# Six routed groups instead of five in the second attention stage, with a shorter opening sequence in the sorted-experts stage

A Trainium2 kernel in raw Bass, reviewed for correctness before it was run.

## The reference

~~~python
import numpy as np
import jax
import jax.numpy as jnp
def _softmax(x, axis=-1):
    return jax.nn.softmax(x, axis=axis)
def _gelu(x):
    return jax.nn.gelu(x, approximate=True)
def _silu(x):
    return jax.nn.silu(x)
def _sigmoid(x):
    return jax.nn.sigmoid(x)
def _layernorm(x, axis=-1, eps=1e-05):
    m = jnp.mean(x, axis=axis, keepdims=True)
    v = jnp.var(x, axis=axis, keepdims=True)
    return (x - m) / jnp.sqrt(v + eps)
def _scatter_add(tgt, idx, src, axis=0):
    return tgt.at[idx].add(src)
def _segment_sum(src, seg, n):
    return jax.ops.segment_sum(src, seg, n)
kernel_name = 'mk_xattn_ffn_d2_seqx_r8_e1818b'
def setup_inputs(seed: int=0):
    np.random.seed(seed)
    _w = jnp.asarray
    def _rec_inputs():
        import jax
        import jax.numpy as jnp
        _rk = jax.random.key(seed)
        x = -0.0002928 + 1 * jax.random.normal(jax.random.fold_in(_rk, 1), (64, 64, 128), jnp.float32)
        _lenS = 64 - jax.random.randint(jax.random.fold_in(_rk, 7), (64,), 0, max(1, 64 // 4) + 1, jnp.int32)
        _lenS2 = 64 - jax.random.randint(jax.random.fold_in(_rk, 8), (64,), 0, max(1, 64 // 4) + 1, jnp.int32)
        _ctx_2048P = jax.random.normal(jax.random.fold_in(_rk, 11), (64, 16, 256), jnp.float32)
        _ctx_2048c = jax.random.dirichlet(jax.random.fold_in(_rk, 511), 0.3 * jnp.ones((16,), jnp.float32), (64, 64))
        _ctx_2048t = jnp.einsum('bsk,bkd->bsd', _ctx_2048c, _ctx_2048P)
        _ctx_2048t = _ctx_2048t * jax.lax.rsqrt(jnp.mean(jnp.square(_ctx_2048t)) + 1e-12) * 0.953939
        ctx_2048 = -0.000514642 + 1.00011 * (_ctx_2048t + 0.3 * jax.random.normal(jax.random.fold_in(_rk, 611), (64, 64, 256), jnp.float32))
        return (x, ctx_2048)
    x, ctx_2048 = _rec_inputs()
    def _L0_xattn_setup():
        import jax, jax.numpy as jnp
        import numpy as np
        NUM_HEADS = 16
        key = jax.random.key(seed)
        ks = jax.random.split(key, 5)
        dim = 128
        B, N, N_c = (4, 128, 32)
        x = jax.random.normal(ks[0], (B, N, dim), dtype=jnp.float32)
        context = jax.random.normal(ks[1], (B, N_c, 2 * dim), dtype=jnp.float32)
        w_qkv = jax.random.normal(ks[2], (3 * dim, dim), dtype=jnp.float32) * 0.02
        w_proj = jax.random.normal(ks[3], (dim, dim), dtype=jnp.float32) * 0.02
        b_proj = jax.random.normal(ks[4], (dim,), dtype=jnp.float32) * 0.02
        return {'x': x, 'context': context, 'w_qkv': w_qkv, 'w_proj': w_proj, 'b_proj': b_proj}
    _L0_xattn_all = _L0_xattn_setup()
    _L0_xattn_in = {k: v for k, v in _L0_xattn_all.items() if k in ('w_qkv', 'w_proj', 'b_proj')}
    del _L0_xattn_all
    def _L0_ffn_setup():
        import jax, jax.numpy as jnp
        import numpy as np
        B, S, H, E, I, MAX_K, A_HID = (2, 256, 128, 8, 336, 6, 50)
        key = jax.random.key(seed)
        ks = jax.random.split(key, 10)
        sc = 0.02
        return {'hidden_states': jax.random.normal(ks[0], (B, S, H), dtype=jnp.float32), 'router_w': jax.random.normal(ks[1], (E, H), dtype=jnp.float32) * sc, 'actor_w1': jax.random.normal(ks[2], (A_HID, H), dtype=jnp.float32) * sc, 'actor_b1': jnp.zeros((A_HID,), dtype=jnp.float32), 'actor_w2': jax.random.normal(ks[3], (MAX_K, A_HID), dtype=jnp.float32) * sc, 'actor_b2': jnp.zeros((MAX_K,), dtype=jnp.float32), 'gate_w': jax.random.normal(ks[4], (E, I, H), dtype=jnp.float32) * sc, 'up_w': jax.random.normal(ks[5], (E, I, H), dtype=jnp.float32) * sc, 'down_w': jax.random.normal(ks[6], (E, H, I), dtype=jnp.float32) * sc}
    _L0_ffn_all = _L0_ffn_setup()
    _L0_ffn_in = {k: v for k, v in _L0_ffn_all.items() if k in ('router_w', 'actor_w1', 'actor_b1', 'actor_w2', 'actor_b2', 'gate_w', 'up_w', 'down_w')}
    del _L0_ffn_all
    def _L1_xattn_setup():
        import jax, jax.numpy as jnp
        import numpy as np
        B, N, DIM = (8, 512, 128)
        M, CTX = (32, 256)
        HEADS, DH = (16, 64)
        INNER = HEADS * DH
        EPS = 1e-06
        def _split_heads(t):
            b, n, _ = t.shape
            return t.reshape(b, n, HEADS, DH).transpose(0, 2, 1, 3)
        key = jax.random.key(seed)
        ks = jax.random.split(key, 6)
        x = jax.random.normal(ks[0], (B, N, DIM), dtype=jnp.float32)
        context = jax.random.normal(ks[1], (B, M, CTX), dtype=jnp.float32)
        Wq = jax.random.normal(ks[2], (DIM, INNER), dtype=jnp.float32) / np.sqrt(DIM)
        Wkv = jax.random.normal(ks[3], (CTX, 2 * INNER), dtype=jnp.float32) / np.sqrt(CTX)
        null_kv = jax.random.normal(ks[4], (2, DH), dtype=jnp.float32) / np.sqrt(2.0)
        Wout = jax.random.normal(ks[5], (INNER, DIM), dtype=jnp.float32) / np.sqrt(INNER)
        ln_scale = jnp.ones((DIM,), dtype=jnp.float32)
        ln_bias = jnp.zeros((DIM,), dtype=jnp.float32)
        return {'x': x, 'context': context, 'Wq': Wq, 'Wkv': Wkv, 'null_kv': null_kv, 'Wout': Wout, 'ln_scale': ln_scale, 'ln_bias': ln_bias}
    _L1_xattn_all = _L1_xattn_setup()
    _L1_xattn_in = {k: v for k, v in _L1_xattn_all.items() if k in ('Wq', 'Wkv', 'null_kv', 'Wout', 'ln_scale', 'ln_bias')}
    del _L1_xattn_all
    def _L1_ffn_setup():
        import jax, jax.numpy as jnp
        import numpy as np
        D, H, O, E, TOPK = (128, 512, 128, 8, 2)
        B, S = (4, 128)
        key = jax.random.key(seed)
        ks = jax.random.split(key, 12)
        std = 0.02
        return {'hidden_states': jax.random.normal(ks[0], (B, S, D), dtype=jnp.float32), 'norm_weight': jnp.ones((D,), dtype=jnp.float32), 'router_w': jax.random.normal(ks[1], (E, D), dtype=jnp.float32) * std, 'sw1': jax.random.normal(ks[2], (D, H), dtype=jnp.float32) * (1.0 / np.sqrt(D)), 'sb1': jnp.zeros((H,), dtype=jnp.float32), 'sw2': jax.random.normal(ks[3], (H, O), dtype=jnp.float32) * (1.0 / np.sqrt(H)), 'sb2': jnp.zeros((O,), dtype=jnp.float32), 'ew1': jax.random.normal(ks[4], (E, D, H), dtype=jnp.float32) * (1.0 / np.sqrt(D)), 'eb1': jnp.zeros((E, H), dtype=jnp.float32), 'ew2': jax.random.normal(ks[5], (E, H, O), dtype=jnp.float32) * (1.0 / np.sqrt(H)), 'eb2': jnp.zeros((E, O), dtype=jnp.float32)}
    _L1_ffn_all = _L1_ffn_setup()
    _L1_ffn_in = {k: v for k, v in _L1_ffn_all.items() if k in ('norm_weight', 'router_w', 'sw1', 'sb1', 'sw2', 'sb2', 'ew1', 'eb1', 'ew2', 'eb2')}
    del _L1_ffn_all
    return {'x': x, 'ctx_2048': ctx_2048, 'L0_xattn_w_qkv': _L0_xattn_in['w_qkv'], 'L0_xattn_w_proj': _L0_xattn_in['w_proj'], 'L0_xattn_b_proj': _L0_xattn_in['b_proj'], 'L0_ffn_router_w': _L0_ffn_in['router_w'], 'L0_ffn_actor_w1': _L0_ffn_in['actor_w1'], 'L0_ffn_actor_b1': _L0_ffn_in['actor_b1'], 'L0_ffn_actor_w2': _L0_ffn_in['actor_w2'], 'L0_ffn_actor_b2': _L0_ffn_in['actor_b2'], 'L0_ffn_gate_w': _L0_ffn_in['gate_w'], 'L0_ffn_up_w': _L0_ffn_in['up_w'], 'L0_ffn_down_w': _L0_ffn_in['down_w'], 'L1_xattn_Wq': _L1_xattn_in['Wq'], 'L1_xattn_Wkv': _L1_xattn_in['Wkv'], 'L1_xattn_null_kv': _L1_xattn_in['null_kv'], 'L1_xattn_Wout': _L1_xattn_in['Wout'], 'L1_xattn_ln_scale': _L1_xattn_in['ln_scale'], 'L1_xattn_ln_bias': _L1_xattn_in['ln_bias'], 'L1_ffn_norm_weight': _L1_ffn_in['norm_weight'], 'L1_ffn_router_w': _L1_ffn_in['router_w'], 'L1_ffn_sw1': _L1_ffn_in['sw1'], 'L1_ffn_sb1': _L1_ffn_in['sb1'], 'L1_ffn_sw2': _L1_ffn_in['sw2'], 'L1_ffn_sb2': _L1_ffn_in['sb2'], 'L1_ffn_ew1': _L1_ffn_in['ew1'], 'L1_ffn_eb1': _L1_ffn_in['eb1'], 'L1_ffn_ew2': _L1_ffn_in['ew2'], 'L1_ffn_eb2': _L1_ffn_in['eb2']}
def reference(x, ctx_2048, L0_xattn_w_qkv, L0_xattn_w_proj, L0_xattn_b_proj, L0_ffn_router_w, L0_ffn_actor_w1, L0_ffn_actor_b1, L0_ffn_actor_w2, L0_ffn_actor_b2, L0_ffn_gate_w, L0_ffn_up_w, L0_ffn_down_w, L1_xattn_Wq, L1_xattn_Wkv, L1_xattn_null_kv, L1_xattn_Wout, L1_xattn_ln_scale, L1_xattn_ln_bias, L1_ffn_norm_weight, L1_ffn_router_w, L1_ffn_sw1, L1_ffn_sb1, L1_ffn_sw2, L1_ffn_sb2, L1_ffn_ew1, L1_ffn_eb1, L1_ffn_ew2, L1_ffn_eb2):
    import jax
    import jax.numpy as jnp
    def _L0_xattn_ref(x, context, w_qkv, w_proj, b_proj):
        import jax, jax.numpy as jnp
        import numpy as np
        NUM_HEADS = 16
        B, N, C = x.shape
        H = NUM_HEADS
        D = C // H
        scale = D ** (-0.5)
        qkv = (x @ w_qkv.T).reshape(B, N, 3, H, D).transpose(2, 0, 3, 1, 4)
        q, k, v = (qkv[0], qkv[1], qkv[2])
        N_c = context.shape[1]
        kv = context.reshape(B, N_c, 2, H, D).transpose(2, 0, 3, 1, 4)
        extra_k, extra_v = (kv[0], kv[1])
        k = jnp.concatenate([extra_k, k], axis=2)
        v = jnp.concatenate([extra_v, v], axis=2)
        dtype = q.dtype
        attn = jnp.einsum('bhnd,bhmd->bhnm', q * scale, k).astype(jnp.float32)
        attn = jax.nn.softmax(attn, axis=-1).astype(dtype)
        out = jnp.einsum('bhnm,bhmd->bhnd', attn, v)
        out = out.transpose(0, 2, 1, 3).reshape(B, N, C)
        return out @ w_proj.T + b_proj
    def _L0_ffn_ref(hidden_states, router_w, actor_w1, actor_b1, actor_w2, actor_b2, gate_w, up_w, down_w):
        import jax, jax.numpy as jnp
        import numpy as np
        B, S, H, E, I, MAX_K, A_HID = (2, 256, 128, 8, 336, 6, 50)
        probs = jax.nn.softmax(jnp.einsum('bsh,eh->bse', hidden_states, router_w).astype(jnp.float32), axis=-1)
        a_h = jax.nn.gelu(jnp.einsum('bsh,ah->bsa', hidden_states, actor_w1) + actor_b1)
        actor_logits = jnp.clip(jnp.einsum('bsa,ka->bsk', a_h, actor_w2) + actor_b2, -30.0, 30.0)
        sampled_k = jnp.argmax(actor_logits, axis=-1) + 1
        order = jnp.argsort(-probs, axis=-1)
        rank = jnp.argsort(order, axis=-1)
        mask = rank < sampled_k[..., None]
        scores = jnp.where(mask, probs, 0.0).astype(hidden_states.dtype)
        out = jnp.zeros_like(hidden_states)
        for e in range(E):
            g = jnp.einsum('bsh,ih->bsi', hidden_states, gate_w[e])
            u = jnp.einsum('bsh,ih->bsi', hidden_states, up_w[e])
            y = jnp.einsum('bsi,hi->bsh', jax.nn.silu(g) * u, down_w[e])
            out = out + scores[..., e:e + 1] * y
        return out
    def _L1_xattn_ref(x, context, Wq, Wkv, null_kv, Wout, ln_scale, ln_bias):
        import jax, jax.numpy as jnp
        import numpy as np
        B, N, DIM = (8, 512, 128)
        M, CTX = (32, 256)
        HEADS, DH = (16, 64)
        INNER = HEADS * DH
        EPS = 1e-06
        def _split_heads(t):
            b, n, _ = t.shape
            return t.reshape(b, n, HEADS, DH).transpose(0, 2, 1, 3)
        scale = DH ** (-0.5)
        b = x.shape[0]
        q = _split_heads(jnp.einsum('bnd,df->bnf', x, Wq))
        kv = jnp.einsum('bmc,cf->bmf', context, Wkv)
        k, v = jnp.split(kv, 2, axis=-1)
        k, v = (_split_heads(k), _split_heads(v))
        nk = jnp.broadcast_to(null_kv[0], (b, HEADS, 1, DH))
        nv = jnp.broadcast_to(null_kv[1], (b, HEADS, 1, DH))
        k = jnp.concatenate((nk, k), axis=-2)
        v = jnp.concatenate((nv, v), axis=-2)
        q = q * scale
        sim = jnp.einsum('bhid,bhjd->bhij', q, k)
        attn = jax.nn.softmax(sim, axis=-1)
        out = jnp.einsum('bhij,bhjd->bhid', attn, v)
        out = out.transpose(0, 2, 1, 3).reshape(b, -1, INNER)
        out = jnp.einsum('bnf,fd->bnd', out, Wout)
        mu = jnp.mean(out, axis=-1, keepdims=True)
        var = jnp.var(out, axis=-1, keepdims=True)
        out = (out - mu) * jax.lax.rsqrt(var + EPS) * ln_scale + ln_bias
        return out
    def _L1_ffn_ref(hidden_states, norm_weight, router_w, sw1, sb1, sw2, sb2, ew1, eb1, ew2, eb2):
        import jax, jax.numpy as jnp
        import numpy as np
        D, H, O, E, TOPK = (128, 512, 128, 8, 2)
        B, S = (4, 128)
        b, s, d = hidden_states.shape
        var = jnp.mean(jnp.square(hidden_states), axis=-1, keepdims=True)
        normed = hidden_states * jax.lax.rsqrt(var + 1e-08) * norm_weight
        shared = jnp.maximum(normed @ sw1 + sb1, 0.0) @ sw2 + sb2
        flat = normed.reshape(-1, d)
        T = flat.shape[0]
        probs = jax.nn.sigmoid(flat @ router_w.T)
        scores, idx = jax.lax.top_k(probs, TOPK)
        w = scores / (jnp.sum(scores, axis=-1, keepdims=True) + 1e-06)
        comb = jnp.zeros((T, E), dtype=flat.dtype)
        comb = comb.at[jnp.arange(T)[:, None], idx].add(w)
        h = jnp.maximum(jnp.einsum('td,edh->teh', flat, ew1) + eb1[None, :, :], 0.0)
        eo = jnp.einsum('teh,eho->teo', h, ew2) + eb2[None, :, :]
        routed = jnp.einsum('teo,te->to', eo, comb)
        return shared + routed.reshape(b, s, -1)
    x = x + _L0_xattn_ref(_layernorm(x, axis=-1), ctx_2048, L0_xattn_w_qkv, L0_xattn_w_proj, L0_xattn_b_proj)
    x = x + _L0_ffn_ref(_layernorm(x, axis=-1), L0_ffn_router_w, L0_ffn_actor_w1, L0_ffn_actor_b1, L0_ffn_actor_w2, L0_ffn_actor_b2, L0_ffn_gate_w, L0_ffn_up_w, L0_ffn_down_w)
    x = x + _L1_xattn_ref(_layernorm(x, axis=-1), ctx_2048, L1_xattn_Wq, L1_xattn_Wkv, L1_xattn_null_kv, L1_xattn_Wout, L1_xattn_ln_scale, L1_xattn_ln_bias)
    x = x + _L1_ffn_ref(_layernorm(x, axis=-1), L1_ffn_norm_weight, L1_ffn_router_w, L1_ffn_sw1, L1_ffn_sb1, L1_ffn_sw2, L1_ffn_sb2, L1_ffn_ew1, L1_ffn_eb1, L1_ffn_ew2, L1_ffn_eb2)
    return x
_drawn_inputs = setup_inputs
def setup_inputs(seed=0):
    import zlib
    import numpy as np
    out = dict(_drawn_inputs(seed))
    spreads = {'L0_ffn_actor_b1': (0.0, 0.8),
     'L0_ffn_actor_b2': (0.0, 0.8),
     'L1_xattn_ln_scale': (1.0, 0.2),
     'L1_xattn_ln_bias': (0.0, 0.1),
     'L1_ffn_norm_weight': (1.0, 0.2),
     'L1_ffn_sb1': (0.0, 0.1),
     'L1_ffn_sb2': (0.0, 0.1),
     'L1_ffn_eb1': (0.0, 0.293),
     'L1_ffn_eb2': (0.0, 0.1)}
    factors = {'L0_ffn_router_w': 4.497,
     'L0_ffn_actor_w1': 8.0,
     'L0_ffn_actor_w2': 8.0,
     'L0_ffn_gate_w': 4.051,
     'L0_ffn_up_w': 4.065,
     'L0_ffn_down_w': 3.869}
    for name, (base, spread) in spreads.items():
        noise = np.random.default_rng([zlib.crc32(name.encode()), seed]).standard_normal(out[name].shape)
        drawn = base * np.exp(spread * noise) if base else spread * noise
        out[name] = jnp.asarray(drawn.astype(out[name].dtype))
    for name, factor in factors.items():
        out[name] = (out[name] * factor).astype(out[name].dtype)
    return out
~~~

## The kernel before

This version passed the check below.

Parts that the change does not touch are left out, as marked.

~~~python
from contextlib import ExitStack, contextmanager
from itertools import product
import numpy as np
import concourse.bass as bass
from concourse import mybir
F32 = mybir.dt.float32
F32R = mybir.dt.float32r
ALU = mybir.AluOpType
ACT = mybir.ActivationFunctionType
AX = mybir.AxisListType
P = 128
B, N, C = 64, 64, 128
UNITS = B * N // P
GROUP = 4
GROUPS = UNITS // GROUP
ROUTED = 5
COLS = GROUP * P
H = 16
PAIRS = H // 2
D0, D1 = 8, 64
KEYS0 = 2 * N
FOUR = 4
BAND = FOUR * D0
E = 8
HIDDEN0 = 336
CHUNKS = E * HIDDEN0 // P
WHOLE = HIDDEN0 // P
REST = HIDDEN0 - WHOLE * P
MIXED_AFTER = (0, 2, 4, 5, 7)
LN_EPS = 1e-5
ROW = C + 2
REGION = B * N
TILE = 512
TILES = 2 * B * N // TILE + E - 1
def chunk_plan():
    plan, mixed = [], []
    for m in range(len(MIXED_AFTER)):
        parts, at = [], m * P
        while at < (m + 1) * P:
            e, first = at // REST, at % REST
            count = min(REST - first, (m + 1) * P - at)
            parts.append((e, WHOLE * P + first, count))
            at += count
        mixed.append(parts)
    for e in range(E):
        plan += [[(e, i * P, P)] for i in range(WHOLE)]
        if e in MIXED_AFTER:
            plan.append(mixed[MIXED_AFTER.index(e)])
    return plan
class Earlier:
    def __init__(self):
        self.sems, self.held = [], ExitStack()
    def clear(self, eng, part=0, parts=1):
        for s in self.sems[part::parts]:
            eng.sem_clear(s)
    def replace(self, sems, held):
        self.held.close()
        self.sems, self.held = sems, held
@contextmanager
def stage(nc, earlier):
    with ExitStack() as ctx:
        taken, held = [], ExitStack()
        ctx.sem = lambda name: taken.append(held.enter_context(nc.semaphore(name))) or taken[-1]
        with ExitStack() as blocks:
            ctx.block = lambda: blocks.enter_context(nc.Block())
            yield ctx
        earlier.replace(taken, held)
# ... lines 68 to 82 left out
def finish_stats(nc, ctx, tag, stats, mean, rstd, rms):
    var = ctx.enter_context(nc.sbuf_tensor(f"{tag}_var", [P, UNITS], F32))
    tmp = ctx.enter_context(nc.sbuf_tensor(f"{tag}_tmp", [P, 2, UNITS], F32))
    root = ctx.enter_context(nc.sbuf_tensor(f"{tag}_root", [P, UNITS], F32))
# ... lines 87 to 117 left out
class ExpertWeights:
    PIECE = CHUNKS * P * 3 // 8
    SLOTS = 4
    def __init__(self, nc, ctx, a):
        def split(name, shape):
            return [ctx.enter_context(nc.sbuf_tensor(f"b_{name}_{n}", shape, F32R)) for n in ("hi", "lo")]
# ... lines 124 to 126 left out
        self.rw = ctx.enter_context(nc.sbuf_tensor("b_rw", [P, 2, E], F32R))
# ... lines 128 to 136 left out
def attention0(nc, earlier, x, stats, ident, headmask, x_in, w_qkvT, w_projT, b_proj, ctx_kT, ctx_v, consts,
               rows, coming):
    with stage(nc, earlier) as ctx:
        def sb(name, shape, dt=F32):
            return ctx.enter_context(nc.sbuf_tensor("a_" + name, shape, dt))
        def ps(name, shape):
            return ctx.enter_context(nc.psum_tensor("a_" + name, shape, F32))
# ... lines 144 to 196 left out
        DEPTH = 4
        AFTER = 4
# ... lines 199 to 486 left out
class Tally:
    AHEAD = 8
# ... lines 489 to 494 left out
class Routing:
    def __init__(self, nc, ctx):
        def sb(name, shape, dt=F32):
            return ctx.enter_context(nc.sbuf_tensor("route_" + name, shape, dt))
# ... lines 499 to 506 left out
class SplitWeights:
    def __init__(self, nc, ctx, tag, jobs, nth, raw=None, slots=3):
        self.jobs, self.slots, self.nth = jobs, slots, nth
        widest = max(src.shape[1] for _, _, src in jobs)
        self.raw = (ctx.enter_context(nc.sbuf_tensor(f"{tag}_raw", [P, self.slots, widest], F32)) if raw is None
# ... lines 512 to 546 left out
def experts(nc, earlier, x, stats, ident, a, gates, held, coming):
    tag = "b_"
    S = CHUNKS
    PLAN = chunk_plan()
    MATS = 2
    ZG, ZU = 3, 2
    LAG = 4
    HF, HS = 3, 7
    WS = 4
    AH = 50
    KMAX = 6
    TOTAL = GROUPS * S
    START = 26
    READ = S + LAG
    FINISH = READ + 5
    hook = dict(norm=-26, xT=-21, x_lo=-20, router=-17, hidden=-16, soft=-16, exp=-15, ranks=(-14, -13, -12, -11),
                logits=-12, choose=(-10, -9, -8), scT=-5)
    gate_tiles = []
    tile_of, last_use = [], {}
# ... lines 566 to 573 left out
    with stage(nc, earlier) as ctx:
        def sb(name, shape, dt=F32):
            return ctx.enter_context(nc.sbuf_tensor(tag + name, shape, dt))
        def ps(name, shape):
            return ctx.enter_context(nc.psum_tensor(tag + name, shape, F32))
# ... lines 579 to 613 left out
        xn_done, xT_ps_done, xhi_done, xlo_done = (tally(n) for n in ("xn", "xT_ps", "xhi", "xlo"))
        router_done, summed, max_done, soft_done = (tally(n) for n in ("router", "summed", "max", "soft"))
        hidden_done, gelu_done, logits_done, al_done = (tally(n) for n in ("hidden", "gelu", "logits", "al"))
        exp_done, scored, scT_ps_done, scT_done = (tally(n) for n in ("exp", "scored", "scT_ps", "scT"))
        r_step = sem("r_step")
# ... lines 619 to 749 left out
        def _(pe):
# ... lines 751 to 774 left out
            for n in ticks:
                g = due(n, hook["xT"])
                if g is not None:
# ... lines 778 to 781 left out
                    m.then_inc(xT_ps_done.sem, 1)
                g = due(n, hook["router"])
                if g is not None:
                    pe.wait_ge(xlo_done.sem, xlo_done.at(g + 1))
# ... lines 786 to 797 left out
                if g is not None:
# ... lines 799 to 804 left out
                    m.then_inc(fin_ps_done.sem, 1)
                g = due(n, hook["logits"])
                if g is not None:
                    pe.wait_ge(loaded, 16 * len(small))
# ... lines 809 to 827 left out
        def _(dve):
# ... lines 829 to 854 left out
            def ranks(g, n):
# ... lines 856 to 868 left out
                if n == 3:
                    link(dve.tensor_reduce(rank[:, :, :], gt[:, :, :, :], AX.X, ALU.add))
            def choose(g, n):
                if n == 0:
                    dve.wait_ge(logits_done.sem, logits_done.at(g + 1))
# ... lines 874 to 904 left out
            for n in ticks:
# ... lines 906 to 922 left out
                for k, offset in enumerate(hook["ranks"]):
                    g = due(n, offset)
                    if g is not None:
                        ranks(g, k)
                for k, offset in enumerate(hook["choose"]):
                    g = due(n, offset)
                    if g is not None:
                        choose(g, k)
                g = due(n, FINISH + 4)
                if g is not None:
# ... lines 933 to 935 left out
class Norms:
    FIRST_PART = UNITS - GROUP
    def __init__(self, nc, ctx):
        def sb(name, shape):
            return ctx.enter_context(nc.sbuf_tensor("norms_" + name, shape, F32))
# ... lines 941 to 965 left out
class ProjectionWeights:
    PIECE = 256
    def __init__(self, nc, ctx, a, raw):
        def split(name, shape):
            return [ctx.enter_context(nc.sbuf_tensor(f"c_{name}_{n}", shape, F32R)) for n in ("hi", "lo")]
# ... lines 971 to 980 left out
def attention1(nc, earlier, x, stats, ident, a, route, dest_rows, held, norms):
    with stage(nc, earlier) as ctx:
        def sb(name, shape, dt=F32):
            return ctx.enter_context(nc.sbuf_tensor("c_" + name, shape, dt))
        def ps(name, shape):
            return ctx.enter_context(nc.psum_tensor("c_" + name, shape, F32))
# ... lines 987 to 992 left out
        CC = 2
        INNER = H * D1
        PAIR = 2 * P
        QUADS = PAIRS // 2
# ... lines 997 to 1079 left out
        LAST_Q = 2 * UNITS
# ... lines 1081 to 1083 left out
        def group_at(n, after):
            g, odd = divmod(n - after - 10, GROUP)
            return g if odd == 0 and 0 <= g < ROUTED else None
        def is_qk(u):
            return -2 <= u < UNITS - 2
# ... lines 1089 to 1113 left out
        def _(pool):
# ... lines 1115 to 1164 left out
            def route_on_pool(n):
# ... lines 1166 to 1180 left out
                for j, (lo, hi) in enumerate(((0, 3), (3, 6), (6, 2 * GROUP))):
                    g = group_at(n, 9 + j)
                    if g is not None and g + 1 < ROUTED:
                        scatter(g, lo, hi)
            for n in ticks:
# ... lines 1186 to 1190 left out
                if n in split_at:
                    weights.rest(pool, *split_at[n], True)
            pool.wait_ge(scattered, 16 * 2 * GROUP * (ROUTED - 1))
        @block.scalar
        def _(act):
# ... lines 1196 to 1257 left out
            def roots(w):
                if is_unit(w) and w % GROUP == GROUP - 1:
                    g = w // GROUP
                    act.wait_ge(var_done.sem, var_done.at(g + 1))
                    act.activation(y_root[:, :], y_var[:, :], ACT.Sqrt).then_inc(root_done.sem, 1)
                    if 1 <= g <= ROUTED:
                        act.wait_ge(r_var_done.sem, r_var_done.at(g))
                        act.wait_ge(r_scaled.sem, r_scaled.at(g - 1))
# ... lines 1266 to 1305 left out
        def _(pe):
# ... lines 1307 to 1410 left out
            def turn_out(w):
                if is_unit(w) and w % 2 == 0:
# ... lines 1413 to 1416 left out
                    m.then_inc(y_turned.sem, 1)
            def positions(g, n):
                pe.wait_ge(masked.sem, masked.at(g + 1))
                pe.wait_ge(lo_x.sem, lo_x.at(min(n + 4, UNITS)))
# ... lines 1421 to 1426 left out
            for n in ticks:
# ... lines 1428 to 1437 left out
                if group_at(n, 6) is not None:
                    positions(group_at(n, 6), n)
                turn_x(n + 4)
                turn_probs(n - 1, 0)
# ... lines 1442 to 1444 left out
        def _(dve):
# ... lines 1446 to 1551 left out
            def next_stats(w):
                if is_unit(w) and w % GROUP == GROUP - 1:
                    g = w // GROUP
                    dve.wait_ge(added_up.sem, added_up.at(g + 1))
                    for u in range(g * GROUP, (g + 1) * GROUP):
                        m = dve.bn_stats(stats[:, u, :], x[:, u, :])
                    if g < ROUTED or g == GROUPS - 2:
                        then(m)
                    if g == GROUPS - 2:
# ... lines 1561 to 1579 left out
            def reduce(m):
                dve.wait_ge(multiplied.sem, multiplied.at(m + 1))
                dve.tensor_reduce(raw[:, m % GROUP, :], prod[:, m % 2, :, :], AX.X, ALU.add).then_inc(reduced.sem, 1)
            def logits(g):
                per_row = lambda t: t[:, g % 2, :].unsqueeze(2).to_broadcast([P, GROUP, E])
                dve.wait_ge(reduced.sem, reduced.at(GROUP * (g + 1)))
# ... lines 1586 to 1592 left out
            def probabilities(g):
# ... lines 1594 to 1596 left out
                dve.reciprocal(both[:, 0, :, :], both[:, 0, :, :]).then_inc(prob_done.sem, 1)
            def choose(g):
                ahead = ge[:, :, :, :].rearrange("p u e j -> p u (e j)")
                beats = gt[:, :, :, :].rearrange("p u e j -> p u (e j)")
# ... lines 1601 to 1612 left out
                then(dve.tensor_reduce(route.in_group[:, :], mask[:, :, :].bitcast(F32).rearrange("p u e -> p e u"), AX.X,
                                       ALU.add))
            def take_positions(g):
                dve.wait_ge(pos_done.sem, pos_done.at(g + 1))
                dve.tensor_tensor(both[:, 1, :, :], pos_ps, route.first_row[:, :].unsqueeze(1).to_broadcast([P, GROUP, E]),
                                  ALU.add).then_inc(pos_taken.sem, 1)
            def pick(g):
# ... lines 1620 to 1625 left out
                then(dve.tensor_reduce(pair[:, :, :, :], chosen[:, :, :, :, :], AX.X, ALU.add))
            def place(g):
                if g:
                    dve.wait_ge(scattered, 16 * 2 * GROUP * g)
# ... lines 1630 to 1636 left out
            def route_on_dve(n):
# ... lines 1638 to 1641 left out
                if g is not None:
                    choose(g)
                g = group_at(n, 5)
                if g is not None:
                    probabilities(g)
                g = group_at(n, 4)
                if g is not None:
                    reduce(GROUP * g + 2)
                    reduce(GROUP * g + 3)
                    logits(g)
                g = group_at(n, 2)
                if g is not None:
                    reduce(GROUP * g)
                    reduce(GROUP * g + 1)
            for n in ticks:
# ... lines 1657 to 1666 left out
                if group_at(n, 8) is not None:
                    place(group_at(n, 8))
                add_up(n - 6)
                x_lower(n + 4)
                if group_at(n, 6) is not None:
                    take_positions(group_at(n, 6))
                if n in split_at:
                    weights.rest(dve, *split_at[n], False)
# ... lines 1675 to 1685 left out
def sorted_experts(nc, earlier, x, stats, ident, a, rows, planes, out, route, norms):
    tag = "d_"
    CH = 4
    JOBS = GROUPS + TILES
    NEW = GROUPS - ROUTED
    FIRST = 3
    AFTER = FIRST + TILES
    MOVED = FIRST + E
    BEGUN = 2
    LAG = 4
    ZS, HF, HS, XS = 3, 4, 6, 4
    WS = 3
    PAY, XN = 3, 3
    W = 2 * CH * P
    with stage(nc, earlier) as ctx:
        def sb(name, shape, dt=F32):
            return ctx.enter_context(nc.sbuf_tensor(tag + name, shape, dt))
        def ps(name, shape):
            return ctx.enter_context(nc.psum_tensor(tag + name, shape, F32))
# ... lines 1705 to 1764 left out
        xn_done, xT_done, xhi_done, xlo_done = (tally(n) for n in ("xn", "xT", "xhi", "xlo"))
        router_done, logit_half, logit_done, sig_done = (tally(n) for n in ("router", "logit_half", "logit", "sig"))
        masked, pos_done, pos_taken, dest_done = (tally(n) for n in ("masked", "pos", "pos_taken", "dest"))
        z_done, h_act, h_dve, hi_done, lo_done, down_done = (tally(n) for n in ("z", "h_act", "h_dve", "hi", "lo", "down"))
        y_done, fin_done, out_done, tail_done, twin_done = (tally(n) for n in ("y", "fin", "out", "tail", "twin"))
        r_step, t_step, m_step = sem("r_step"), sem("t_step"), sem("m_step")
        totalled, counted, planned = sem("totalled"), sem("counted"), sem("planned")
# ... lines 1772 to 1776 left out
        BY_POOL = 3
        SUMS_AT = ((JOBS, 2), (JOBS + 1, 0), (JOBS + 1, 1), (JOBS + 1, 2))
# ... lines 1779 to 1788 left out
        PREP_JOBS = len(jobs)
# ... lines 1790 to 1795 left out
        DRAIN_JOBS = PREP_JOBS + 10
# ... lines 1797 to 1804 left out
        def group_of(i):
            return (i + ROUTED) % GROUPS
        def share(k, c):
            n, steps = len(jobs) - DRAIN_JOBS, (FIRST - BEGUN) * CH
# ... lines 1809 to 1936 left out
                    pool.tensor_tensor(tiles, tiles, parts_of[i][:, :, n * C:(n + 1) * C], ALU.add).then_inc(pool_summed.sem, 1)
                    if n == 0:
                        pool.wait_ge(pool_summed.sem, pool_summed.at(2 * i + 1))
        @block.scalar
        def _(act):
            for m in (xhi_done, twin_done, sig_done, h_act, hi_done, y_done):
                m.credit(act)
            def x_part(k):
                act.wait_ge(xT_done.sem, xT_done.at(k + 1))
                act.wait_ge(z_done.sem, z_done.at(CH * max(k - XS + 1, 0)))
                act.activation(x_hi[:, k % XS, :], t_ps[:, :], ACT.Copy, scale=norm_w[:, 0:1]).then_inc(xhi_done.sem, 1)
            def twin(g):
                act.wait_ge(xn_done.sem, xn_done.at(g + 1))
                if g == PAY - 1:
                    act.wait_ge(scattered_last, 16 * 2 * GROUP)
                act.activation(pay[g][:, :, :, 2:], xn[:, g % XN, :, :].unsqueeze(1).to_broadcast([P, 2, GROUP, C]),
                               ACT.Copy).then_inc(twin_done.sem, 1)
            def sigmoid(g):
                act.wait_ge(logit_done.sem, logit_done.at(g + 1))
                act.wait_ge(dest_done.sem, dest_done.at(g - 1))
                act.activation(both[:, g % 2, 0, :, :], logit[:, :, :], ACT.Sigmoid).then_inc(sig_done.sem, 1)
            def hidden(s):
                k, c = divmod(s, CH)
                if s < CH * JOBS and not on_dve(k, c):
                    act.wait_ge(z_done.sem, z_done.at(s + 1))
                    act.wait_ge(lo_done.sem, lo_done.at(s + 1 - HF))
                    act.activation(h[:, s % HF, :], z_ps[:, s % ZS, :], ACT.Relu,
                                   bias=bias(k, c)).then_inc(h_act.sem, 1)
                if 0 <= s - 1 < CH * JOBS:
                    q = s - 1
                    wait_h(act, q + 1)
                    act.wait_ge(down_done.sem, down_done.at(q + 1 - HS))
                    act.activation(h_hi[:, q % HS, :], h[:, q % HF, :], ACT.Copy).then_inc(hi_done.sem, 1)
            def drain():
                weights.scalar(act, 0, 1)
                act.wait_ge(norm_in, 16)
                x_part(0)
                weights.scalar(act, 1, 3)
                act.wait_ge(loaded, 16 * len(small))
                twin(0)
                sigmoid(0)
                x_part(1)
                hidden(0)
                hidden(1)
                norms.scalar(act, last_part, norm_asked, norm_rooted)
                twin(1)
                hidden(2)
                weights.scalar(act, 3, 5)
                sigmoid(1)
                x_part(2)
                hidden(3)
                twin(2)
                hidden(4)
                weights.scalar(act, 5, 7)
                sigmoid(2)
                hidden(5)
                hidden(6)
                weights.scalar(act, 7, 9)
                hidden(7)
                weights.scalar(act, 9, DRAIN_JOBS)
            def step(k, c):
                weights.scalar(act, *share(k, c))
                if c == 0:
                    j = k - 2
                    act.wait_ge(down_done.sem, down_done.at(CH * j + CH))
                    act.wait_ge(fin_done.sem, fin_done.at(j - 1))
                    act.activation(y_sb[:, j % 2, :], y_ps[:, j % 2, :], ACT.Identity,
                                   bias=bias(j, CH)).then_inc(y_done.sem, 1)
                hidden(CH * k + c)
                if FIRST <= k + 1 < JOBS and c == (3 if k + 1 == FIRST else 1):
                    x_part(k + 1)
            drain()
            ticks(step)
        @block.tensor
        def _(pe):
            for m in (xT_done, router_done, pos_done, z_done, down_done, fin_done):
                m.credit(pe)
            def three(dst, hi, lo, m_hi, m_lo, start=True, stop=True):
                pe.matmul(dst, hi, m_hi, start=start, stop=False)
                pe.matmul(dst, hi, m_lo, start=False, stop=False)
                return pe.matmul(dst, lo, m_hi, start=False, stop=stop)
            def turn(dst, source):
                for i in range(GROUP):
                    m = pe.transpose(dst[:, i * P:(i + 1) * P], source(i), ident[:, :])
                return m
            def router(g):
                weights.wait(pe, PREP_JOBS)
                pe.wait_ge(xlo_done.sem, xlo_done.at(g + 1))
                pe.wait_ge(pos_taken.sem, pos_taken.at(g))
                of = lambda t, i: t[:, g % XS, i * P:(i + 1) * P]
                for i in range(GROUP):
                    pe.matmul(logit_ps[:, i, :, :], of(x_hi, i), rw[:, :, :], start=True, stop=False)
                    m = pe.matmul(logit_ps[:, i, 0, :], of(x_lo, i), rw[:, 0, :], start=False, stop=True)
                m.then_inc(router_done.sem, 1)
            def positions(g):
                pe.wait_ge(masked.sem, masked.at(g + 1))
                pe.wait_ge(pos_taken.sem, pos_taken.at(g))
                pe.wait_ge(logit_done.sem, logit_done.at(g + 1))
                pe.matmul(pos_ps, sums[:, 0, :], mask[:, :, :], start=True, stop=False)
                for u in range(1, GROUP):
                    pe.matmul(pos_ps[:, u:GROUP, :], sums[:, 1, :], mask[:, 0:GROUP - u, :], start=False, stop=False)
                pe.matmul(pos_ps, sums[:, 1, :], seen[:, :].unsqueeze(1).to_broadcast([P, GROUP, E]),
                          start=False, stop=True).then_inc(pos_done.sem, 1)
            def up(k, c):
                s = CH * k + c
                if c == 0:
                    pe.wait_ge(xlo_done.sem, xlo_done.at(k + 1))
                    if k == 0:
                        weights.wait(pe, PREP_JOBS + 1)
                    if k == FIRST:
                        weights.wait(pe, len(jobs))
                    if MOVED <= k < AFTER:
                        pe.wait_ge(up_in[(k - MOVED) % WS], 32 * ((k - MOVED) // WS + 1))
                if s >= ZS:
                    wait_read(pe, s - ZS)
                w = parts(up_tab, up_slot, k)
                three(z_ps[:, s % ZS, :], block_of(w, 0, c), block_of(w, 1, c),
                      x_hi[:, k % XS, :], x_lo[:, k % XS, :]).then_inc(z_done.sem, 1)
            def down(k, c):
                s = CH * k + c
                if c == 0:
                    pe.wait_ge(y_done.sem, y_done.at(k - 1))
                    if k == 0:
                        weights.wait(pe, PREP_JOBS + 2)
                    if MOVED <= k < AFTER:
                        pe.wait_ge(down_in[(k - MOVED) % WS], 16 * ((k - MOVED) // WS + 1))
                pe.wait_ge(lo_done.sem, lo_done.at(s + 1))
                w = parts(down_tab, down_slot, k)
                three(y_ps[:, k % 2, :], block_of(w, 0, c), block_of(w, 1, c), h_hi[:, s % HS, :], h_lo[:, s % HS, :],
                      c == 0, c == CH - 1).then_inc(down_done.sem, 1)
            def turn_shared(i):
                pe.wait_ge(xn_done.sem, xn_done.at(i + 1))
                pe.wait_ge(xlo_done.sem, xlo_done.at(job_of(i)))
                turn(t_ps, lambda u: xn[:, i % XN, u, :]).then_inc(xT_done.sem, 1)
            def turn_rows(k):
                t = k - FIRST
                pe.wait_ge(xg_in[t % 2], 16 * (t // 2 + 1))
                pe.wait_ge(xlo_done.sem, xlo_done.at(k))
                turn(t_ps, lambda i: xg[:, t % 2, i, 2:]).then_inc(xT_done.sem, 1)
            def products(s):
                if s < CH * JOBS:
                    up(s // CH, s % CH)
                if 0 <= s - LAG < CH * JOBS:
                    down((s - LAG) // CH, (s - LAG) % CH)
            def drain():
                turn_shared(0)
                router(0)
                turn_shared(1)
                products(0)
                products(1)
                positions(0)
                products(2)
                router(1)
                turn_shared(2)
                products(3)
                positions(1)
                products(4)
                router(2)
                products(5)
                positions(2)
                products(6)
                products(7)
            def step(k, c):
                if k == BEGUN and c == 0:
                    pe.wait_ge(pos_taken.sem, pos_taken.at(NEW))
                    pe.wait_ge(totalled, 1)
                    pe.matmul(r_ps[:, GROUP * E:(GROUP + 1) * E], sums[:, 1, :], seen[:, :], start=True, stop=True
                              ).then_inc(counted, 1)
                if tile(k + 1) and k + 1 > FIRST and c == 1:
                    turn_rows(k + 1)
                if AFTER <= k + 1 < JOBS and c == 1:
                    turn_shared(nth_shared(k + 1))
                if c == 2:
                    j = k - 2
                    pe.wait_ge(y_done.sem, y_done.at(j + 1))
                    pe.wait_ge(out_done.sem, out_done.at(j))
                    turn(f_ps, lambda i: y_sb[:, j % 2, i * P:(i + 1) * P]).then_inc(fin_done.sem, 1)
                products(CH * k + c)
                if k + 1 == FIRST and c == 3:
                    turn_rows(FIRST)
            drain()
            ticks(step)
        @block.vector
        def _(dve):
            for m in (xn_done, xlo_done, logit_half, logit_done, masked, pos_taken, dest_done, h_dve, lo_done, out_done,
                      tail_done, summed):
                m.credit(dve)
            steps = {r_step: 0, t_step: 0, m_step: 0}
            def link(ins, chain):
                steps[chain] += 1
                ins.then_inc(chain, 1)
                dve.wait_ge(chain, steps[chain])
            def normalise(g):
                if g >= XN:
                    dve.wait_ge(xT_done.sem, xT_done.at(job_of(g - XN) + 1))
                    dve.wait_ge(twin_done.sem, twin_done.at(min(g - XN + 1, NEW)))
                for i in range(GROUP):
                    u = group_of(g) * GROUP + i
                    m = dve.tensor_scalar(xn[:, g % XN, i, :], x[:, u, :], mean[:, u:u + 1], rstd[:, u:u + 1],
                                          ALU.subtract, ALU.mult)
                m.then_inc(xn_done.sem, 1)
            def x_part(k):
                dve.wait_ge(xhi_done.sem, xhi_done.at(k + 1))
                dve.scalar_tensor_tensor(out=x_lo[:, k % XS, :], in0=t_ps[:, :], scalar=norm_w[:, 0:1],
                                         in1=x_hi[:, k % XS, :].bitcast(F32), op0=ALU.mult, op1=ALU.subtract
                                         ).then_inc(xlo_done.sem, 1)
            def logits(g):
                dve.wait_ge(router_done.sem, router_done.at(g + 1))
                dve.wait_ge(sig_done.sem, sig_done.at(g))
                dve.tensor_copy(logit[:, :, :], logit_ps[:, :, 1, :]).then_inc(logit_half.sem, 1)
                dve.wait_ge(logit_half.sem, logit_half.at(g + 1))
                dve.tensor_tensor(logit[:, :, :], logit_ps[:, :, 0, :], logit[:, :, :], ALU.add
                                  ).then_inc(logit_done.sem, 1)
            def choose(g, c):
                probs = both[:, g % 2, 0, :, :]
                by_j = probs.unsqueeze(2).to_broadcast([P, GROUP, E, E])
# ... lines 2153 to 2166 left out
                link(dve.tensor_reduce(in_group[:, :], mask[:, :, :].bitcast(F32).rearrange("p u e -> p e u"), AX.X, ALU.add),
                     r_step)
            def take_positions(g):
                dve.wait_ge(pos_done.sem, pos_done.at(g + 1))
                dve.tensor_tensor(both[:, g % 2, 1, :, :], pos_ps, first_row[:, :].unsqueeze(1).to_broadcast([P, GROUP, E]),
                                  ALU.add).then_inc(pos_taken.sem, 1)
            def place(g):
                dve.wait_ge(pos_taken.sem, pos_taken.at(g + 1))
                for n in range(2):
# ... lines 2176 to 2202 left out
                link(dve.tensor_reduce(which[:, :], past[:, :, :], AX.X, ALU.add), m_step)
                link(dve.tensor_tensor(past[:, :, :], past[:, :, :], wide(extra), ALU.mult), m_step)
                link(dve.tensor_reduce(skipped[:, :], past[:, :, :], AX.X, ALU.add), m_step)
                link(dve.scalar_tensor_tensor(out=at_row[:, :], in0=skipped[:, :], scalar=-float(TILE), in1=tile_base,
                                              op0=ALU.mult, op1=ALU.add), m_step)
                link(dve.scalar_tensor_tensor(out=at_row[:, :], in0=which[:, :], scalar=float(REGION), in1=at_row[:, :],
                                              op0=ALU.mult, op1=ALU.add), m_step)
                dve.tensor_scalar(tile_row[:, :], at_row[:, :], float(E * REGION), None, ALU.min).then_inc(planned, 1)
                dve.tensor_scalar(tile_expert[:, :], which[:, :], float(E - 1), 1.0, ALU.min, ALU.add
                                  ).then_inc(planned, 1)
            def low(s):
                k, c = divmod(s, CH)
                if s < CH * JOBS and on_dve(k, c):
                    dve.wait_ge(z_done.sem, z_done.at(s + 1))
                    dve.wait_ge(lo_done.sem, lo_done.at(s + 1 - HF))
                    dve.tensor_scalar(h[:, s % HF, :], z_ps[:, s % ZS, :], bias(k, c), 0.0,
                                      ALU.add, ALU.max).then_inc(h_dve.sem, 1)
                q = s - 2
                if 0 <= q < CH * JOBS:
                    dve.wait_ge(hi_done.sem, hi_done.at(q + 1))
                    dve.wait_ge(down_done.sem, down_done.at(q + 1 - HS))
                    dve.tensor_tensor(h_lo[:, q % HS, :], h[:, q % HF, :], h_hi[:, q % HS, :].bitcast(F32),
                                      ALU.subtract).then_inc(lo_done.sem, 1)
            def drain():
                normalise(0)
                weights.rest(dve, 0, 1, False)
                dve.wait_ge(norm_in, 16)
                x_part(0)
                normalise(1)
                weights.rest(dve, 1, 3, False)
                dve.wait_ge(loaded, 16 * len(small))
                logits(0)
                choose(0, 1)
                choose(0, 2)
                x_part(1)
                take_positions(0)
                place(0)
                norms.vector(dve, stats, last_part, norm_steps, [0], norm_asked, norm_rooted, norm_ready)
                low(2)
                weights.rest(dve, 3, 5, False)
                logits(1)
                dve.wait_ge(norm_ready, 1)
                normalise(2)
                choose(1, 1)
                choose(1, 2)
                low(3)
                x_part(2)
                take_positions(1)
                place(1)
                low(4)
                weights.rest(dve, 5, 7, False)
                logits(2)
                choose(2, 1)
                choose(2, 2)
                low(5)
                take_positions(2)
                dve.tensor_tensor(seen[:, :], seen[:, :].bitcast(F32), in_group[:, :], ALU.add).then_inc(totalled, 1)
                place(2)
                low(6)
                weights.rest(dve, 7, 9, False)
                low(7)
                weights.rest(dve, 9, DRAIN_JOBS, False)
            def join(i):
                tiles = x[:, group_of(i) * GROUP:(group_of(i) + 1) * GROUP, :]
                dve.wait_ge(fetched[i], 16)
                dve.wait_ge(out_done.sem, out_done.at(job_of(i) + 1))
                for n in range(2):
                    dve.tensor_tensor(tiles, tiles, parts_of[i][:, :, n * C:(n + 1) * C], ALU.add).then_inc(summed.sem, 1)
                    if n == 0:
                        dve.wait_ge(summed.sem, summed.at(2 * (i - BY_POOL) + 1))
            def step(k, c):
                weights.rest(dve, *share(k, c), False)
                low(CH * k + c)
                if k == BEGUN and c == 2:
                    tile_map()
                if AFTER <= k + 2 < JOBS and c == 0:
                    normalise(nth_shared(k + 2))
                if c == 3:
                    j = k - 2
                    dve.wait_ge(fin_done.sem, fin_done.at(j + 1))
                    f = f_ps[:, :].rearrange("p (u f) -> p u f", f=C)
                    if shared(j):
                        g = group_of(nth_shared(j))
                        tiles = x[:, g * GROUP:(g + 1) * GROUP, :]
                        dve.tensor_tensor(tiles, f, tiles, ALU.add).then_inc(out_done.sem, 1)
                    else:
                        t = j - FIRST
                        if t >= 2:
                            dve.wait_ge(added[t % 2], 16 * GROUP * (t // 2))
                        dve.wait_ge(tail_done.sem, tail_done.at(t + 1))
                        dve.tensor_tensor(y_out[:, t % 2, :, :], f, tail[:, t % 4, :, 1:2].to_broadcast([P, GROUP, C]),
                                          ALU.mult).then_inc(out_done.sem, 1)
                if AFTER <= k + 1 < JOBS and c == 2:
                    x_part(k + 1)
                if tile(k + 1) and c == (3 if k + 1 == FIRST else 2):
                    x_part(k + 1)
                    t = k + 1 - FIRST
                    dve.wait_ge(xg_in[t % 2], 16 * (t // 2 + 1))
                    if t >= 4:
                        dve.wait_ge(out_done.sem, out_done.at(FIRST + t - 3))
                    link(dve.tensor_copy(tail[:, t % 4, :, :], xg[:, t % 2, :, 0:2]), t_step)
                    link(dve.scalar_tensor_tensor(out=pad[:, :], in0=tail[:, t % 4, :, 0], scalar=0.0, in1=dummy[:, t % 2, :],
                                                  op0=ALU.is_equal, op1=ALU.mult), t_step)
                    dve.scalar_tensor_tensor(out=back[:, t, :], in0=pad[:, :], scalar=-1.0, in1=tail[:, t % 4, :, 0],
                                             op0=ALU.add, op1=ALU.add).then_inc(tail_done.sem, 1)
                if (k, c) in SUMS_AT:
                    join(BY_POOL + SUMS_AT.index((k, c)))
            drain()
            ticks(step)
            for i in range(BY_POOL + len(SUMS_AT), GROUPS):
                join(i)
def program(nc, a, rows, gates, planes, out):
    with ExitStack() as ctx:
        earlier = Earlier()
        x = ctx.enter_context(nc.sbuf_tensor("x_resid", [P, UNITS, C], F32))
        stats = ctx.enter_context(nc.sbuf_tensor("x_stats", [P, UNITS, 6], F32))
        ident = ctx.enter_context(nc.sbuf_tensor("identity", [P, P], F32))
        headmask = ctx.enter_context(nc.sbuf_tensor("headmask", [P, FOUR], F32))
# ... lines 2321 to 2348 left out
def layout(inp):
# ... lines 2350 to 2379 left out
    d["c_nk"] = np.tile(null[0], 2)[:, None]
    d["c_nv"], d["c_nv_wide"] = np.broadcast_to(null[1], (P, D1)), np.broadcast_to(np.tile(null[1], 2)[:, None], (P, P))
# ... lines 2382 to 2403 left out
    d["headmask"] = np.tile(np.repeat(np.eye(FOUR, dtype=np.float32), D0, axis=0), (FOUR, 1))
    return {k: np.ascontiguousarray(v) for k, v in d.items()}
def kernel(**inputs):
# ... lines 2407 to 2410 left out
    args = {k[3:-5]: nc.dram_tensor(k, v.shape, mybir.dt.from_np(v.dtype), kind="ExternalInput").ap()
            for k, v in arrays.items()}
    rows = nc.dram_tensor("rows_dram", (E * REGION + TILE, ROW), F32, kind="Internal").ap()
    gates = nc.dram_tensor("gates_dram", (GROUPS, E, COLS), F32, kind="Internal").ap()
    planes = nc.dram_tensor("planes_dram", (2 * (B * N + TILE), C), F32, kind="Internal").ap()
    out = nc.dram_tensor("out_dram", (B * N, C), F32, kind="ExternalOutput").ap()
# ... lines 2417 to 2420 left out
~~~

## The change

Eight groups of 512 tokens must be routed before the sorted-expert tiles can run. `ROUTED` goes from 5 to 6, so the second attention stage routes and scatters one more group under its own work. The sorted-experts stage then has only `NEW = 2` groups left to route. The third group's twin, sigmoid, router, positions, choose and place steps therefore leave the opening sequences of ScalarE, TensorE and VectorE, which shortens the path to the first expert tile.

~~~diff
--- before.py
+++ after.py
@@ -12,9 +12,9 @@
 B, N, C = 64, 64, 128
 UNITS = B * N // P
 GROUP = 4
 GROUPS = UNITS // GROUP
-ROUTED = 5
+ROUTED = 6
 COLS = GROUP * P
 H = 16
 PAIRS = H // 2
 D0, D1 = 8, 64
@@ -1984,12 +1984,10 @@
                 weights.scalar(act, 3, 5)
                 sigmoid(1)
                 x_part(2)
                 hidden(3)
-                twin(2)
                 hidden(4)
                 weights.scalar(act, 5, 7)
-                sigmoid(2)
                 hidden(5)
                 hidden(6)
                 weights.scalar(act, 7, 9)
                 hidden(7)
@@ -2090,11 +2088,9 @@
                 turn_shared(2)
                 products(3)
                 positions(1)
                 products(4)
-                router(2)
                 products(5)
-                positions(2)
                 products(6)
                 products(7)
             def step(k, c):
                 if k == BEGUN and c == 0:
@@ -2250,15 +2246,10 @@
                 take_positions(1)
                 place(1)
                 low(4)
                 weights.rest(dve, 5, 7, False)
-                logits(2)
-                choose(2, 1)
-                choose(2, 2)
                 low(5)
-                take_positions(2)
                 dve.tensor_tensor(seen[:, :], seen[:, :].bitcast(F32), in_group[:, :], ALU.add).then_inc(totalled, 1)
-                place(2)
                 low(6)
                 weights.rest(dve, 7, 9, False)
                 low(7)
                 weights.rest(dve, 9, DRAIN_JOBS, False)
~~~

## The check

The check is the build for the chip, then a run in the instruction-level simulator with its race detector on. The run must end, and the outputs must be finite and agree with the reference within bounds. The ways it can end:

A. it passes
B. a data race: two accesses to the same memory (SBUF, PSUM or DRAM) that nothing orders, a PSUM bank conflict among them
C. a semaphore race: a wait that different increments can meet, or an increment or clear that is not ordered with a wait and can change what the wait sees
D. deadlock or hang: instructions wait on each other for ever, whether the build finds the cycle, the simulator stops, or the run times out
E. NaN or inf turns up in an output or on the way
F. wrong values: finite, but they differ from the reference by more than the check allows
G. a read of memory that was never written or still holds another tile's data, or an access out of bounds
H. the build refuses the kernel: no space, an operand or instruction that the hardware rules do not allow, or a check of the builder such as low-precision accumulation
I. the chip stops the program with an error

## The review, before the run

Constants after the change: `GROUPS` = 8, `ROUTED` = 6, `NEW` = 2, `TILES` = 23, `JOBS` = 31, `AFTER` = 26. `FIRST`, `PAY` and `XN` stay at 3.

**Least trusted: which group each shared job normalises.** `group_of(i)` is `(i + ROUTED) % GROUPS`.
- Before, jobs 0, 1, 2 were groups 5, 6, 7. Now they are 6, 7, 0.
- `Norms.FIRST_PART = UNITS - GROUP` = 28, so the early part covers units 0..27, groups 0..6. Attention1 reaches it at `if g == GROUPS - 2`.
- Group 7, units 28..31, is left for `norms.vector(dve, stats, last_part, ...)` in the VectorE drain, paired with `norms.scalar(act, last_part, ...)`.
- The old order fits: `normalise(0)`, `normalise(1)`, `norms.vector(...)`, `dve.wait_ge(norm_ready, 1)`, `normalise(2)`. Job 2 was group 7 and came after its statistics.
- Now `normalise(1)` handles group 7. It reads `mean[:, u:u + 1]` and `rstd[:, u:u + 1]` for u = 28..31, still ahead of `norms.vector`.
- The `norm_ready` wait now protects group 0, whose statistics were ready long ago.

Nothing visible writes those four columns earlier. Routing in attention1 covers groups 0..5 only. VectorE itself later produces these columns, so its own program order puts the read before the write. No semaphore blocks and no cross-engine race need appear.

If the columns were never written, they hold NaN. `xn` for job 1 becomes NaN, then `t_ps`, `x_hi`, the logits and `pay[1]`. If the bytes were recycled from an earlier stage, the read is stale: either refused, or 512 tokens are wrong.

**Second doubt: `scattered_last`.** Its only visible wait is in `twin`, under `if g == PAY - 1`, so only `twin(2)` executed it.
- With `twin(2)` gone, `pay[2]` is no longer overwritten by it, so that hazard disappears.
- The same wait may also have ordered the last attention group's scatter into `rows` before the tile gathers. The DMA engines page of the Trainium skill says a shared queue does not order a write before a later read.
- If the omitted code lacks its own wait, this is a DRAM race, but it comes later than `normalise(1)`.

**Attention1 with a sixth group.** `group_at` gives group 5 at n = 30 + after.
- The reduces fall at n = 32 and 34, `probabilities` at 35, `positions` and `take_positions` at 36, and `place` at 38.
- `add_up(n - 6)` already needs n = 37. The end of `ticks` is not shown, so reaching 38 is likely but unproved.
- `scatter` runs for g ≤ 4, with its last part at n = 37. The pool's closing wait scales with `ROUTED - 1`.
- `roots` uses `1 <= g <= ROUTED`, so g = 6 exists.

**Checked and found safe.**
- Router, logit, position and destination steps are removed consistently on the three shown engines. Each of groups 0 and 1 keeps one producer and one consumer.
- TensorE at `BEGUN` waits `pos_taken.at(NEW)` = 2, and two `take_positions` remain. `totalled` is still incremented once.
- The final `seen` update now follows `choose(1, 2)` and `take_positions(1)`. The latter waits `pos_done`, so TensorE has finished reading `seen`.
- `normalise(g)` for g ≥ 3 clamps with `min(g - XN + 1, NEW)`, so it asks for at most 2 twins and two arrive.
- `x_part(2)`, `turn_shared(2)` and `normalise(2)` are kept, so job 2 still has its transpose and both halves.
- `join` and the shared-result add both use `group_of`, so output addresses follow the rotation.
- PSUM layout, matmul flags, shapes and dtypes are unchanged.
- Pool loops over the new groups are not shown. A hard-coded third group would hang.

The fault in the normalisation order is firm. Its symptom depends on what those statistics bytes held. NaN propagation is most likely, an explicit refusal of the read next.

A 3%, B 10%, C 1%, D 5%, E 36%, F 16%, G 27%, H 1%, I 1%

Forecast: E

## The result

The version read memory that it had not written, or went out of bounds.

~~~text
RuntimeError: Attempt to read data for sbuf tensor norms_mean (id: 18) accessed memory that's uninitialized
~~~

## The repair

A later version passed the same check. Against the failing version:

~~~diff
--- before.py
+++ after.py
@@ -1965,26 +1965,26 @@
                 if 0 <= s - 1 < CH * JOBS:
                     q = s - 1
                     wait_h(act, q + 1)
                     act.wait_ge(down_done.sem, down_done.at(q + 1 - HS))
                     act.activation(h_hi[:, q % HS, :], h[:, q % HF, :], ACT.Copy).then_inc(hi_done.sem, 1)
             def drain():
                 weights.scalar(act, 0, 1)
                 act.wait_ge(norm_in, 16)
                 x_part(0)
+                norms.scalar(act, last_part, norm_asked, norm_rooted)
                 weights.scalar(act, 1, 3)
                 act.wait_ge(loaded, 16 * len(small))
                 twin(0)
                 sigmoid(0)
                 x_part(1)
                 hidden(0)
                 hidden(1)
-                norms.scalar(act, last_part, norm_asked, norm_rooted)
                 twin(1)
                 hidden(2)
                 weights.scalar(act, 3, 5)
                 sigmoid(1)
                 x_part(2)
                 hidden(3)
                 hidden(4)
                 weights.scalar(act, 5, 7)
                 hidden(5)
@@ -2218,32 +2218,32 @@
                     dve.wait_ge(hi_done.sem, hi_done.at(q + 1))
                     dve.wait_ge(down_done.sem, down_done.at(q + 1 - HS))
                     dve.tensor_tensor(h_lo[:, q % HS, :], h[:, q % HF, :], h_hi[:, q % HS, :].bitcast(F32),
                                       ALU.subtract).then_inc(lo_done.sem, 1)
             def drain():
                 normalise(0)
                 weights.rest(dve, 0, 1, False)
                 dve.wait_ge(norm_in, 16)
                 x_part(0)
+                norms.vector(dve, stats, last_part, norm_steps, [0], norm_asked, norm_rooted, norm_ready)
+                dve.wait_ge(norm_ready, 1)
                 normalise(1)
                 weights.rest(dve, 1, 3, False)
                 dve.wait_ge(loaded, 16 * len(small))
                 logits(0)
                 choose(0, 1)
                 choose(0, 2)
                 x_part(1)
                 take_positions(0)
                 place(0)
-                norms.vector(dve, stats, last_part, norm_steps, [0], norm_asked, norm_rooted, norm_ready)
                 low(2)
                 weights.rest(dve, 3, 5, False)
                 logits(1)
-                dve.wait_ge(norm_ready, 1)
                 normalise(2)
                 choose(1, 1)
                 choose(1, 2)
                 low(3)
                 x_part(2)
                 take_positions(1)
                 place(1)
                 low(4)
                 weights.rest(dve, 5, 7, False)
~~~

## Which parts matter

Each of these was run through the same check:

- the repair without its part at lines 1981 to 1981 (from `norms.scalar(act, last_part, norm_asked, norm_rooted)`) of the failing version: passed the check
- the repair without its part at lines 2240 to 2240 (from `dve.wait_ge(norm_ready, 1)`) of the failing version: passed the check
- only the part of the repair at lines 2227 to 2227 (from `normalise(1)`) of the failing version: deadlocked ("DeadlockException: Deadlock detected! / simulate(): machine quiescent with 12 timeline(s) still parked — deadlock: /   core 0 I-21222: parked on SemWait { wait: SyncWait { sync_type: semaphore, id: 155, ant_name: Some("d_sw_w_dve"), wait_mode: sem_ge_imm, wait_value: Some(2), wait_reg: None }, receive_overhead_ns: 0 }")
- the repair without its part at lines 1974 to 1974 (from `weights.scalar(act, 1, 3)`) of the failing version: deadlocked ("DeadlockException: Deadlock detected! / simulate(): machine quiescent with 12 timeline(s) still parked — deadlock: /   core 0 I-21222: parked on SemWait { wait: SyncWait { sync_type: semaphore, id: 155, ant_name: Some("d_sw_w_dve"), wait_mode: sem_ge_imm, wait_value: Some(2), wait_reg: None }, receive_overhead_ns: 0 }")
- the repair without its part at lines 2236 to 2236 (from `norms.vector(dve, stats, last_part, norm_steps, [0], norm_asked, norm_`) of the failing version: failed with a data race ("RaceCondition: Single-core race (core 0) / READ(norms_mean) without proper synchronization with prior op WRITE(norms_mean) which is DVE instruction #1735, but this READ is only synchronized with DVE instructions through #1733. / Prior Instruction I-25311 : DVE TensorTensor out=[dt.float32@norms_mean_set+28:[[32, 128], [1, 4]]] in=[dt.float32@x_stats_set+169:[[192, 128], [6, 4]], dt.float32@x_stats_set+172:[[192, 128], [6, 4]]] op=AluOpType.add  update:S[d_norm_steps]++1")
- only the part of the repair at lines 1974 to 1974 (from `weights.scalar(act, 1, 3)`) of the failing version: read memory that it had not written, or went out of bounds, as before

## Why

**The fault.** The lines at issue are `ROUTED = 6` and the order of the VectorE `drain()`, which the change left as it was around `normalise(1)`.

`group_of(i)` is `(i + ROUTED) % GROUPS`. With 5, jobs 0, 1, 2 were groups 5, 6, 7. With 6 they are groups 6, 7, 0. Group 7 is units 28 to 31, because `u = group_of(g) * GROUP + i`.

`Norms.FIRST_PART = UNITS - GROUP` is 28, so the statistics of those four units are finished only by `norms.vector(dve, stats, last_part, ...)`. The race message under Which parts matter, above, confirms this: that call writes `norms_mean_set+28` with count 4 and reads stats at 169 and 172, which are 28·6+1 and 28·6+4.

The VectorE order was `normalise(0)`, `x_part(0)`, `normalise(1)`, later `norms.vector(...)`, then `dve.wait_ge(norm_ready, 1)`, then `normalise(2)`. That suited group 7 as job 2. Now `normalise(1)` reads `mean[:, u:u + 1]` at u = 28 before the only shown writer. Since `g` is 1, the `if g >= XN` waits are skipped, and the simulator refuses the read of `norms_mean`. The `norm_ready` guard, left in place, was standing in front of group 0, which did not need it.

**The repair.** `norms.vector` and the `norm_ready` wait now precede `normalise(1)`, so the columns are written, and waited for, before they are read. This cures the order. Group 7's `bn_stats` were written in attention1, an earlier stage, so the inputs exist by then.

`norms.scalar` had to move up on ScalarE as well. With only the part at 2227, the run deadlocked. In code order, VectorE meets `norms.vector` before `weights.rest(dve, 1, 3, False)` and `logits(0)`. ScalarE meets `sigmoid(0)` before its old `norms.scalar`. `sigmoid(0)` waits for `logit_done.at(1)`, which comes from `logits(0)`, while `norms.vector` waits for ScalarE's root. That last wait is inferred from the shared arguments `norm_asked` and `norm_rooted`. The printed waiter wants `d_sw_w_dve` at 2, which fits VectorE never reaching its second batch of weight work. Without the part at 1974, no `norms.scalar` is left in ScalarE's `drain()`, and the same deadlock is reported.

Only the part at 1974 leaves the VectorE order alone, and the original failure returns.

The old `norms.vector` must go. With both calls present, the second rewrites columns 28 to 31 and the detector reports a race on `norms_mean`. A likely reason is that the call starts from a fresh `[0]` and the semaphores already hold the values its waits ask for. The reader is not named.

Two deletions are not needed for the check: the old `norms.scalar` at 1981 and the old `norm_ready` wait at 2240. Each was kept in turn and the run passed. Keeping both together is not run.

**Unrelated.** The removal of the third group's `twin`, `sigmoid`, `router`, `positions`, `logits`, `choose`, `take_positions` and `place` stays in the version that passed.

**Not settled.** The bodies of `norms.vector` and `norms.scalar` are not printed. Whether the new `norm_ready` wait is needed by itself is not run. Which engine holds the printed deadlock waiter is not shown.

## On a chip

By the order of the code it would do harm: VectorE would normalise group 7, 512 tokens, with whatever bytes lay in `mean` and `rstd`, and both routing and outputs of those tokens would be wrong unless those bytes happened to hold the right statistics. No semaphore shown would stop it. The claim that the chip would let the read through rests on the code alone, and no chip run is shown.

## The review in hindsight

The review found the cause. The deciding step was working out the rotation ("Now they are 6, 7, 0"), setting it against `FIRST_PART` = 28, and noting that `normalise(1)` reads u = 28..31 "still ahead of `norms.vector`". It also saw that the `norm_ready` wait now guards group 0.

It forecast E, however, with G second at 27%. The step that went wrong is not "If the columns were never written, they hold NaN" itself but the chain drawn from it into `xn`, `t_ps` and the logits. That assumed the read would be carried out and only its value would be noticed later. The question was how the version fails first, and the first event in that chain is the read itself. The review had already established that nothing visible wrote those columns before it, which is the description of G. The alternative of recycled bytes also falls under G if the read is refused, so both branches pointed at least partly there.

The second doubt, about the `scattered_last` wait that went with `twin(2)`, did not bear out. The passing version keeps that removal, under the race detector. The doubt whether attention1's ticks reach the sixth group's `place` is closed the same way.

## What to carry to other kernels

When a constant that rotates or offsets an index changes, list which item each hand-written step now handles, and check that each one's producer still precedes it and is still waited for. A wait placed in front of a given trip does not follow the item it protected: here `norm_ready` stayed in front of `normalise(2)` while its group moved to `normalise(1)`. When a step that exchanges with another engine is moved up, check whether its partner must move too and whether an old call is left behind; here the unmoved partner deadlocked and the duplicated `norms.vector` raced.
